# A change to a kernel

A Trainium2 kernel in raw Bass. Each change is traced through the code before it is run; then its result is given, and at the end why.

## The inputs

From the reference program:

~~~python
kernel_name = 'mk_conv_attn_hybrid_d4_conv_nchw128_r2_2c6f0f'
~~~

The reference program's inputs, by name, type and shape:

~~~text
x: float32 [8, 64, 32, 32]
L0_conv_w_theta: float32 [32, 64]
L0_conv_w_phi: float32 [32, 64]
L0_conv_w_g: float32 [32, 64]
L0_conv_w_last: float32 [64, 32]
L1_conv_w_d: float32 [64, 64, 9]
L1_conv_b_d: float32 [64]
L1_conv_w_u: float32 [64, 64, 9]
L1_conv_b_u: float32 [64]
L1_conv_w_r: float32 [64, 64, 9]
L1_conv_b_r: float32 [64]
L1_conv_w_l: float32 [64, 64, 9]
L1_conv_b_l: float32 [64]
L2_attn_Wq: float32 [512, 64]
L2_attn_Wk: float32 [512, 64]
L2_attn_Wv: float32 [512, 64]
L2_attn_Wu: float32 [64, 512]
L2_attn_bu: float32 [64]
L2_ffn_sigma: float32 [16]
L2_ffn_phi: float32 [2048, 16]
L2_ffn_M_u: float32 [4, 3, 64, 64]
L2_ffn_M_phi_plus: float32 [4, 16, 64, 64]
L2_ffn_M_phi_minus: float32 [4, 16, 64, 64]
L2_ffn_log_weights: float32 [4]
L2_ffn_gumbel: float32 [4]
L3_attn_Wq: float32 [64, 64]
L3_attn_bq: float32 [64]
L3_attn_Wk: float32 [64, 64]
L3_attn_bk: float32 [64]
L3_attn_Wv: float32 [64, 64]
L3_attn_bv: float32 [64]
L3_attn_Wo: float32 [64, 64]
L3_attn_bo: float32 [64]
L3_ffn_gate_w: float32 [32, 64]
L3_ffn_gate_b: float32 [32]
L3_ffn_weight1: float32 [32, 65, 256]
L3_ffn_weight2: float32 [32, 257, 64]
~~~

## The kernel

This version passes the check below. Parts that the changes do not touch are left out, as marked.

~~~python
import numpy as np
from contextlib import ExitStack
import concourse.bass as bass
from concourse import mybir
from concourse.alu_op_type import AluOpType as ALU
F32 = mybir.dt.float32
BF16 = mybir.dt.bfloat16
F16 = mybir.dt.float16
ACT = mybir.ActivationFunctionType
AX = mybir.AxisListType
ds = bass.ds
B, C, H, W = 8, 64, 32, 32
T = H * W
P = 2 * C
G = B // 2
HALF = (slice(0, C), slice(C, P))
BANK = 512
TAPS = 9
PAIRS = W // 2
PADP = 2
ROWP = PAIRS + 2 * PADP
SHIFTS = 2 * PADP + 1
class Memory:
# ... lines 24 to 32 left out
def setup_stage(nc, m, ins):
    with ExitStack() as ctx:
        sb, pb, sem = open_pools(nc, ctx)
        x_in, w_in, ident_ok, zeroed, const_ok = sem("x_in"), sem("w_in"), sem("ident_ok"), sem("pads_zeroed"), sem("const_ok")
        with nc.Block() as block:
# ... lines 38 to 40 left out
            def _(sp):
                load_x(sp, 0)
                sp.dma_start(m.w_g[:, :], ins["L0_conv_w_g"]).then_inc(w_in, 16)
                sp.dma_start(m.w_last[:, :], ins["L0_conv_w_last"]).then_inc(w_in, 16)
                sp.wait_ge(x_in, 32)
            @block.scalar
            def _(act):
                load_x(act, 1)
                act.dma_start(m.w_theta[:, :], ins["L0_conv_w_theta"]).then_inc(w_in, 16)
                act.dma_start(m.w_phi[:, :], ins["L0_conv_w_phi"]).then_inc(w_in, 16)
                act.wait_ge(w_in, 64)
            @block.gpsimd
            def _(pool):
                nc.gpsimd.memset(m.ident[:, :], 0.0).then_inc(zeroed, 1)
                nc.gpsimd.memset(m.average[:, :], 0.0).then_inc(zeroed, 1)
                pool.wait_ge(zeroed, 2)
                nc.gpsimd.affine_select(out=m.ident[:, :], in_=m.ident[:, :], compare_op=ALU.not_equal, fill=1.0,
                                        base=0, pattern=[[-1, P]], channel_multiplier=1).then_inc(ident_ok, 1)
                nc.gpsimd.memset(m.rows[:, :, :, :], 0.0).then_inc(zeroed, 1)
                for t in (m.lin_q[:, :], m.lin_kv[:, :, :], m.lin_o[:, :]):
                    nc.gpsimd.memset(t, 0.0).then_inc(zeroed, 1)
                pool.wait_ge(zeroed, 6)
                for p in range(2):
                    nc.gpsimd.memset(m.average[HALF[p], p * C:(p + 1) * C], 1.0 / C).then_inc(const_ok, 1)
            @block.vector
            def _(dve):
                nc.vector.memset(m.eps[:, :], 1e-5)
                nc.vector.memset(m.win_qk[:, :, :], 0.0)
                nc.vector.memset(m.win_vo[:, :, :], 0.0)
                dve.wait_ge(ident_ok, 1)
                dve.wait_ge(const_ok, 2)
                nc.vector.tensor_tensor(m.centre[:, :], m.ident[:, :], m.average[:, :], ALU.subtract)
                nc.vector.tensor_copy(m.ident_bf[:, :], m.ident[:, :])
def nonlocal_stage(nc, m, extra):
# ... lines 75 to 78 left out
    with ExitStack() as ctx:
# ... lines 80 to 100 left out
        s_score, s_max, s_exp, s_tr, s_ta, s_td, s_pv, s_inv, s_wide, s_scale, s_mul, s_add = (sem("nl_" + n) for n in (
            "scores", "max", "probs", "turned", "turned_act", "turned_dve", "out", "inv", "wide", "scale_taken", "scaled", "added"))
# ... lines 103 to 106 left out
        with nc.Block() as block:
            @block.gpsimd
            def _(pool):
                nc.gpsimd.memset(qk_w[:, :], 0.0).then_inc(fused_c, 1)
                nc.gpsimd.memset(zo_w[:, :], 0.0).then_inc(fused_c, 1)
                pool.wait_ge(fused_c, 2)
                for par in range(2):
                    for p in range(2):
                        nc.gpsimd.tensor_copy(
                            m.rows[HALF[par], :, p::2, PADP:PADP + PAIRS].rearrange("c h g q -> c g h q"),
                            m.x[HALF[p], :, :].rearrange("c g (h q a) -> c g h q a", h=H, a=2)[:, :, :, :, par]).then_inc(placed, 1)
                        pool.wait_ge(placed, 2 * par + p + 1)
                nc.gpsimd.memset(m.cols[:, :, :, :], 0.0)
            @block.tensor
            def _(pe):
# ... lines 122 to 143 left out
                def score(g, i):
                    pe.wait_ge(s_exp, g * NB + (i + 1))
                    p, j, par = i // 8, (i // 2) % 4, i % 2
                    q = qg[HALF[p], 256 * j + par:256 * (j + 1):2]
# ... lines 148 to 158 left out
                def attend(g, n):
# ... lines 160 to 164 left out
                    for k in range(KT):
                        for par in range(2):
                            nc.tensor.matmul(out_ps[HALF[par], :], vg[:, k, p * C:(p + 1) * C], probs_t[(2 * n + par) % 4][:, k, :], start=(k == 0), stop=(k == KT - 1),
                                             skip_group_check=True)
                    pe.wait_ge(s_wide, g * NR + (n + 1))
                    for par in range(2):
                        mm = nc.tensor.matmul(scale_ps[HALF[par], :], wide[n % 2][:, par, :], m.ident[:, :], start=True, stop=True)
# ... lines 172 to 190 left out
            def _(act):
# ... lines 192 to 195 left out
                nc.scalar.copy(xg[:, :], m.x[:, 0, :]).then_inc(xg_ok, 1)
# ... lines 197 to 210 left out
                def body(g, more):
                    for i in range(NB):
                        take(g, i)
                        if i == 0:
                            act.wait_ge(s_pv, g * NR + 2)
                            nc.scalar.copy(vg[:, :, :], values[:, ds(g * KT, KT), :]).then_inc(vg_ok, 1)
                        for ahead in (i + 1, i + 2) if i % 2 else ():
                            if ahead == NB - 1 and more:
                                act.wait_ge(s_score, g * NB + NB)
                                nc.scalar.copy(xg[:, :], m.x_flat[:, ds(g * T + T, T)]).then_inc(xg_ok, 1)
                            if ahead < NB:
                                exp(g, ahead)
                            elif more:
                                exp(g + 1, ahead - NB)
# ... lines 225 to 228 left out
            def _(dve):
# ... lines 230 to 263 left out
                def add(g, n):
                    p, j = n // 4, n % 4
                    dve.wait_ge(s_mul, g * NR + (n + 2))
                    dst = m.rows[:, 8 * j:8 * j + 8, ds(2 * g + p, 1), PADP:PADP + PAIRS]
                    nc.vector.tensor_tensor(dst, scaled[:, :].rearrange("p (h a q) -> p h a q", h=8, a=1), dst, ALU.add).then_inc(s_add, 1)
                def body(g, more):
                    for i in range(NB):
                        if i % 2 == 0 and i:
                            scale(g, i // 2 - 1)
                        take(g, i)
                        if i % 2:
                            spread(g, i // 2)
                        elif i:
                            add(g, i // 2 - 1)
                        if i + 2 < NB:
                            row_max(g, i + 2)
                            if more and i + 3 == NB:
                                nc.vector.tensor_copy(qg[:, :], later[:, ds(g * T + T, T)]).then_inc(qg_ok, 1)
                        elif more:
                            row_max(g + 1, i + 2 - NB)
                    scale(g, NR - 1)
                    add(g, NR - 1)
                row_max(0, 0)
                row_max(0, 1)
                dve.wait_ge(placed, 4)
# ... lines 289 to 295 stand in the diff
        sb, pb, sem = open_pools(nc, ctx)
        conv = [pb(f"conv{tag}{k}", [P, BANK])[:, 0:B * PAIRS].rearrange("p (b q) -> p b q", q=PAIRS) for k in range(2)]
# ... lines 298 to 303 stand in the diff
                for odd in range(2):
                    step(k * 2 + odd, odd, first)
# ... lines 306 to 313 stand in the diff
                def step(n, odd, wn):
                    pe.wait_ge(fetch_ok, n)
                    if not isinstance(n, int):
                        pe.wait_ge(line_ok, n - 1)
                    nc.tensor.matmul(conv[odd][:, :, :], m.ident[:, :], added[odd][:, :, :], start=True, stop=False)
                    pe.wait_ge(line_ok, n)
                    for s in range(SHIFTS):
                        mm = nc.tensor.matmul(conv[odd][:, :, :], m.toeplitz[:, wn, s, :], running[1 - odd][:, :, s:s + PAIRS],
                                              start=False, stop=(s == SHIFTS - 1))
                    mm.then_inc(conv_ok, 1)
                steps(pe, step)
            @block.vector
            def _(dve):
# ... lines 327 to 396 stand in the diff
    AHEAD = 3
    with ExitStack() as ctx:
        sb, pb, sem = open_pools(nc, ctx)
        square = [sb(f"square{tag}{k}", [P, 2 * TP, C]) for k in range(2)]
        var, dev, inv = (sb(f"{n}{tag}", [P, N, 2 * TP]) for n in ("var", "dev", "inv"))
        scaled = [sb(f"scaled{tag}{k}", [P, 2 * TP, C]) for k in range(2)]
        centred = [pb(f"centred{tag}{k}", [P, 2 * TP, C]) for k in range(AHEAD + 1)]
        back = [pb(f"back{tag}{k}", [P, BANK]) for k in range(2)]
        cen_ok, sq_ok, var_ok, dev_ok, inv_ok, scaled_ok, back_ok, out_ok = (sem(n + tag) for n in (
            "centred_ready", "square_ready", "var_ready", "dev_ready", "inv_ready", "scaled_ready", "turned_back", "normed_ready"))
        with nc.Block() as block:
            @block.tensor
            def _(pe):
                def centre(u):
                    if u > AHEAD:
                        pe.wait_ge(scaled_ok, u - AHEAD)
                    for j in range(TP):
                        mm = nc.tensor.matmul(centred[u % (AHEAD + 1)][:, 2 * j:2 * j + 2, :].rearrange("p a c -> p (a c)"),
                                              m.x_flat[:, u * BANK + j * P:u * BANK + (j + 1) * P], m.centre[:, :], start=True, stop=True)
                    mm.then_inc(cen_ok, 1)
                for u in range(AHEAD):
                    centre(u)
                for u in range(N):
                    if u + AHEAD < N:
                        centre(u + AHEAD)
                    pe.wait_ge(scaled_ok, u + 1)
                    if u >= 2:
                        pe.wait_ge(out_ok, u - 1)
                    for j in range(TP):
                        mm = nc.tensor.transpose(back[u % 2][:, j * P:(j + 1) * P], scaled[u % 2][:, 2 * j:2 * j + 2, :].rearrange("p a c -> p (a c)"), m.ident[:, :])
                    mm.then_inc(back_ok, 1)
            @block.scalar
            def _(act):
                for u in range(N + AHEAD):
                    if u < N:
                        act.wait_ge(cen_ok, u + 1)
                        if u >= 2:
                            act.wait_ge(var_ok, u - 1)
                        nc.scalar.activation(square[u % 2][:, :, :], centred[u % (AHEAD + 1)][:, :, :], ACT.Square).then_inc(sq_ok, 1)
                    if 1 <= u <= N:
                        act.wait_ge(var_ok, u)
                        nc.scalar.activation(dev[:, u - 1, :], var[:, u - 1, :], ACT.Sqrt, bias=m.eps[:, 0:1], scale=1.0 / C).then_inc(dev_ok, 1)
                    if u >= AHEAD:
                        act.wait_ge(back_ok, u - AHEAD + 1)
                        nc.scalar.copy(out_piece(u - AHEAD), back[(u - AHEAD) % 2][:, :].rearrange("p (c n) -> p c n", n=P)).then_inc(out_ok, 1)
            @block.vector
            def _(dve):
                for u in range(N + 1):
                    if u < N:
                        dve.wait_ge(sq_ok, u + 1)
                        nc.vector.tensor_reduce(var[:, u, :], square[u % 2][:, :, :], axis=AX.X, op=ALU.add).then_inc(var_ok, 1)
                    if u:
                        dve.wait_ge(dev_ok, u)
                        nc.vector.reciprocal(inv[:, u - 1, :], dev[:, u - 1, :]).then_inc(inv_ok, 1)
                        dve.wait_ge(inv_ok, u)
                        if u > 2:
                            dve.wait_ge(back_ok, u - 2)
                        nc.vector.tensor_tensor(scaled[(u - 1) % 2][:, :, :], centred[(u - 1) % (AHEAD + 1)][:, :, :],
                                                inv[:, u - 1, :].to_broadcast([P, 2 * TP, C]), ALU.mult).then_inc(scaled_ok, 1)
            if extra is not None:
                extra(block, out_ok, N)
HEADS = 8
WINDOW = 32
# ... lines 460 to 465 left out
def window_norm_stage(nc, m, hankel_load=None):
    def piece(u):
        return m.pieces[:, u * NW:(u + 1) * NW, WINDOW:PIECE]
    def history(block, out_ok, n):
        @block.gpsimd
        def _(pool):
            nc.gpsimd.memset(m.pieces[:, ::T // CHUNK, 0:WINDOW], 0.0)
            pool.wait_ge(out_ok, n)
            per = T // CHUNK
            for g in range(G):
                nc.gpsimd.tensor_copy(m.pieces[:, g * per + 1:(g + 1) * per, 0:WINDOW], m.pieces[:, g * per:(g + 1) * per - 1, CHUNK:PIECE])
        if hankel_load is not None:
            @block.sync
            def _(sp):
                hankel_load(nc, m, sp)
    layernorm_stage(nc, m, piece, "w", history)
def window_attention_stage(nc, m):
    HG = HEADS // 4
    NT = HG * NW * 2
    with ExitStack() as ctx:
# ... lines 486 to 498 left out
        (win_ok, q_ok, q_act, q_dve, s_ok, xt_ok, xt_c, sub_ok, p_ok, pt_ok, pt_act, pt_dve, z_ok, max_ok, sum_ok, inv_ok, n_ok,
         zt_c, o_ok, o_c) = (sem("w_" + n) for n in (
             "windows", "queries", "queries_act", "queries_dve", "scores", "xt", "xt_taken", "shifted", "probs", "probs_turned", "pt_act", "pt_dve",
             "heads", "max", "sum", "inv", "normed", "heads_taken", "out", "added"))
        LAST = CHUNKS - 1
        def pipeline(eng, body):
            body(0, 0)
            with eng.Fori(0, (LAST - 2) // 2) as k:
                for odd in (1, 0):
                    body(k * 2 + (2 - odd), odd)
            for i in range(LAST // 2 * 2 - 1, LAST + 1):
                body(i, i % 2)
        def loops(i, d=0):
            return not isinstance(i, int) or 0 <= i + d <= LAST
        with nc.Block() as block:
            @block.gpsimd
            def _(pool):
                def window(i):
                    if not (isinstance(i, int) and i == 0):
                        pool.wait_ge(s_ok, i)
                        pool.wait_ge(xt_ok, i)
                    for p in range(2):
                        c = m.pieces[HALF[p], ds(i, 1), 0:PIECE]
                        for k in range(2):
                            nc.gpsimd.tensor_copy(m.win_x[HALF[p], k::2, p, :],
                                                  c[:, :, k * WINDOW:k * WINDOW + 2 * KEYS].rearrange("p a (w n) -> p (a w) n", n=KEYS)).then_inc(win_ok, 1)
                window(0)
                with pool.Fori(1, CHUNKS) as i:
                    window(i)
            @block.tensor
            def _(pe):
                def query(i):
                    if not (isinstance(i, int) and i == 0):
                        pe.wait_ge(q_dve, i)
                        pe.wait_ge(q_act, i)
                    x = m.pieces[:, ds(i, 1), WINDOW:PIECE].rearrange("p a n -> p (a n)")
# ... lines 535 to 537 left out
                    if not (isinstance(i, int) and i <= 1):
# ... lines 539 to 550 left out
                def scores(i):
# ... lines 552 to 554 left out
                    if not (isinstance(i, int) and i == 0):
# ... lines 556 to 562 left out
                def turn_probs(i):
                    pe.wait_ge(n_ok, i + 1)
                    if not (isinstance(i, int) and i == 0):
# ... lines 566 to 577 left out
                def attend(i, odd):
# ... lines 579 to 581 left out
                    if not (isinstance(i, int) and i == 0):
                        pe.wait_ge(o_c, i)
                    for hg in range(HG):
                        for w in range(NW):
                            mm = nc.tensor.matmul(z_ps[:, hg, w, :], xt[odd][:, w, :], probs_t[:, hg, w, :], start=True, stop=True)
                    mm.then_inc(z_ok, 1)
                def body(i, odd):
# ... lines 589 to 597 left out
                    attend(i, odd)
# ... lines 599 to 605 left out
            def _(act):
                def take_queries(i):
                    act.wait_ge(q_ok, i * 2 + 2)
                    if not (isinstance(i, int) and i == 0):
                        act.wait_ge(s_ok, i)
                    nc.scalar.activation(queries[:, :, 0:4, :], q_ps[:, 0:4, :].rearrange("p h (w n) -> p w h n", w=NW), ACT.Copy).then_inc(q_act, 1)
                def take_windows(i, odd):
                    act.wait_ge(xt_ok, i + 1)
                    if not (isinstance(i, int) and i <= 1):
                        act.wait_ge(z_ok, i - 1)
                    nc.scalar.activation(xt[odd][:, :, :], xt_ps, ACT.Copy).then_inc(xt_c, 1)
                def exps(i):
                    act.wait_ge(sub_ok, (i + 1) * HG)
                    if not (isinstance(i, int) and i == 0):
# ... lines 620 to 624 left out
                def take_heads(i):
                    act.wait_ge(z_ok, i + 1)
                    if not (isinstance(i, int) and i == 0):
                        act.wait_ge(o_ok, i)
                    nc.scalar.activation(heads_t[:, :, :, :], z_ps[:, :, :, :], ACT.Copy).then_inc(zt_c, 1)
                def body(i, odd):
                    take_probs(i)
                    if loops(i, 1):
                        take_windows(i + 1, 1 - odd)
# ... lines 634 to 643 left out
            def _(dve):
                def take_queries(i):
                    dve.wait_ge(q_ok, i * 2 + 1)
                    if not (isinstance(i, int) and i == 0):
                        dve.wait_ge(s_ok, i)
                    nc.vector.tensor_copy(queries[:, :, 4:HEADS, :], q_ps[:, 4:HEADS, :].rearrange("p h (w n) -> p w h n", w=NW)).then_inc(q_dve, 1)
                def shift(i):
# ... lines 651 to 653 left out
                    if not (isinstance(i, int) and i == 0):
# ... lines 655 to 671 left out
                def add(i):
                    dve.wait_ge(o_ok, i + 1)
                    x = m.x_flat[:, ds(i * CHUNK, CHUNK)]
                    nc.vector.scalar_tensor_tensor(out=x, in0=o_ps, scalar=m.win_bias[:, 0:1], in1=x, op0=ALU.add, op1=ALU.add).then_inc(o_c, 1)
                def body(i, odd):
# ... lines 677 to 693 left out
AR = 3
SPAN = 2 * P
SPANS = T // SPAN
PIECES16 = 2
PHI_ROW = SPAN + T
# ... lines 699 to 704 left out
def spectral_stage(nc, m):
    KP = FILTERS // 2
    with ExitStack() as ctx:
# ... lines 708 to 715 left out
        (u_ok, apart_ok, ut_hi, ut_ok, ut_c, f_ok, f_act, f_dve, mk_ok, mix_ok, ar_ok, o_c, zero, first_ok) = (sem("st_" + n) for n in (
            "u", "apart", "ut_high", "ut", "ut_taken", "filtered", "taken_act", "taken_dve", "mix_in", "mixed", "ar_done", "added", "zeroed", "first"))
        def out_of(lo, cnt, par):
            half, first = lo // (T // 2), lo % (T // 2) // 2
            return o_ps[HALF[par], half, :, first:first + cnt // 2]
# ... lines 721 to 724 left out
        with nc.Block() as block:
            @block.gpsimd
            def _(pool):
                with pool.Fori(0, G) as g:
                    pool.wait_ge(ar_ok, g + 1)
                    nc.gpsimd.tensor_copy(u[:, ::-1], m.normed[:, ds(g * (T // 128), T // 128), :].rearrange("p n t -> p (n t)")).then_inc(u_ok, 1)
            @block.tensor
            def _(pe):
# ... lines 733 to 736 left out
                with pe.Fori(0, G) as g:
# ... lines 738 to 740 left out
                    for i in range(SPANS):
                        for par in range(2):
                            first = SPAN * (SPANS - 1 - i) + 1 - par
                            mm = nc.tensor.transpose(f_ps[i // 2][:, (i % 2) * SPAN + par * P:(i % 2) * SPAN + (par + 1) * P],
                                                     u[:, first:first + SPAN - 1:2], m.ident[:, :])
# ... lines 746 to 749 left out
                    for tap in range(AR):
                        if tap == AR - 1:
                            pe.wait_ge(ut_c, g * 2 + 2)
                        for seg, (lo, cnt) in enumerate(SEGMENTS):
                            for par in range(2):
                                first = AR - 1 - tap + lo + par
                                bank = (lo // (T // 2), par)
                                mm = nc.tensor.matmul(out_of(lo, cnt, par), m.ar[:, SCALES - 1 - seg, tap * C:(tap + 1) * C],
                                                      apart[:, :, first:first + cnt - 1:2], start=bank not in opened, stop=False, skip_group_check=True)
                                opened.add(bank)
                    mm.then_inc(ar_ok, 1)
                    def filtered(j, n):
                        for b in range(2):
                            pe.wait_ge(f_act, g * (2 * FILTERS) + j * 4 + (2 * n + b + 1))
                            pe.wait_ge(f_dve, g * (2 * FILTERS) + j * 4 + (2 * n + b + 1))
                            for half in range(2):
                                spans = [i for i in range(SPANS) if i * SPAN < (half + 1) * BANK]
                                for i in spans:
                                    lo = max(half * BANK, i * SPAN)
                                    for hu, hf in PRODUCTS:
                                        mm = nc.tensor.matmul(f_ps[b][:, lo:(half + 1) * BANK], ut[:, hu, b, i, :, :].rearrange("p a c -> p (a c)"),
                                                              m.hankel[:, hf, ds(j * 2 + n, 1), lo - i * SPAN:(half + 1) * BANK - i * SPAN].rearrange("p k t -> p (k t)"),
                                                              start=(i == 0 and (hu, hf) == PRODUCTS[0]), stop=(i == spans[-1] and (hu, hf) == PRODUCTS[-1]))
                            mm.then_inc(f_ok, 1)
                    def mixed(j, n):
# ... lines 775 to 777 left out
                        for seg, (lo, cnt) in enumerate(SEGMENTS):
                            for par in range(2):
                                mm = nc.tensor.matmul(out_of(lo, cnt, par), mixk[n][:, SCALES - 1 - seg, par, :], sums[n][:, :, lo + par:lo + cnt:2],
# ... lines 781 to 788 left out
            def _(act):
                act.sem_inc(f_act, 2)
                act.wait_ge(zero, 1)
                with act.Fori(0, G) as g:
                    act.wait_ge(ar_ok, g + 1)
                    source = m.normed[:, ds(g * (T // 128), T // 128), :].rearrange("p n t -> p (n t)")
                    for b in range(2):
                        nc.scalar.copy(apart[HALF[b], b, AR - 1:], source[HALF[b], :]).then_inc(apart_ok, 1)
                    act.wait_ge(ut_ok, g * 4 + 4)
                    for i in range(2):
                        nc.scalar.copy(tokens(0, i), turned(i)).then_inc(ut_hi, 1)
                    with act.Fori(0, KP) as j:
                        for n in range(2):
                            for b in range(2):
                                act.wait_ge(f_ok, g * (2 * FILTERS) + j * 4 + (2 * n + b + 1))
                                if b == 0:
                                    act.wait_ge(mix_ok, g * FILTERS + j * 2 + (n + 1))
                                nc.scalar.copy(sums[n][HALF[1], b, 1:T], f_ps[b][HALF[1], 0:T - 1]).then_inc(f_act, 1)
            @block.vector
            def _(dve):
                nc.vector.memset(apart[:, :, :], 0.0).then_inc(zero, 1)
                for n in range(2):
                    last = nc.vector.memset(sums[n][HALF[1], :, 0:1], 0.0)
                last.then_inc(first_ok, 1)
                dve.sem_inc(f_dve, 2)
                dve.sem_inc(o_c, 1)
                with dve.Fori(0, G) as g:
# ... lines 816 to 818 left out
                    with dve.Fori(0, KP) as j:
                        for n in range(2):
                            for b in range(2):
                                dve.wait_ge(f_ok, g * (2 * FILTERS) + j * 4 + (2 * n + b + 1))
                                if b == 0:
                                    dve.wait_ge(mix_ok, g * FILTERS + j * 2 + (n + 1))
                                    nc.vector.tensor_copy(mixk[n][:, :, :, :].rearrange("p s a e -> p (s a e)"),
                                                          m.mix[:, ds(j * 2 + n, 1), :, :, :].rearrange("p k s a e -> p (k s a e)")).then_inc(mk_ok, 1)
                                nc.vector.tensor_copy(sums[n][HALF[0], b, :], f_ps[b][HALF[0], :]).then_inc(f_dve, 1)
                    dve.wait_ge(mix_ok, g * FILTERS + (FILTERS + 2))
                    for b in range(2):
                        for par in range(2):
                            x = m.x[HALF[b], ds(g, 1), par::2].rearrange("c g (h n) -> c (g h) n", h=2)
                            last = nc.vector.tensor_tensor(x, o_ps[HALF[par], :, b, :], x, ALU.add)
                    last.then_inc(o_c, 1)
# ... lines 834 to 839 left out
def linear_attention_stage(nc, m):
# ... lines 841 to 844 left out
    with ExitStack() as ctx:
# ... lines 846 to 856 left out
        (kv_ok, kv_c, ke_ok, mn_ok, phi_ok, s_ok, s_c, ksum, q_ok, qe_ok, pq_ok, v_ok, d_ok, h_ok, t_ok, t_c, o_ok, o_c, ones_ok) = (
            sem("l_" + n) for n in ("kv", "kv_taken", "key_exp", "key_min", "phi_k", "sums", "sums_masked", "key_sums", "q", "q_exp", "phi_q", "heads",
                                    "den", "normed", "turned", "turned_taken", "out", "added", "ones"))
        def tiles(u):
            return range(u * HT4, (u + 1) * HT4)
        with nc.Block() as block:
# ... lines 863 to 917 left out
            def _(pool):
                for k in range(2):
                    nc.gpsimd.memset(kv[k][:, :, 2 * P:2 * P + 1], 1.0).then_inc(ones_ok, 1)
                for u in range(UNITS):
                    pool.wait_ge(ke_ok, u + 1)
                    nc.gpsimd.tensor_scalar(key_e[u % 2][:, :, :], key_e[u % 2][:, :, :], 1.0, None, ALU.min).then_inc(mn_ok, 1)
            @block.scalar
            def _(act):
# ... lines 926 to 939 left out
                for g in range(G):
                    if g + 1 < G:
                        exp_queries(g + 1)
                    for n, half in enumerate(HALVES):
# ... lines 944 to 946 left out
                        nc.scalar.copy(heads_t[:, half * BANK:(half + 1) * BANK], s_ps[half][:, :]).then_inc(t_c, 1)
# ... lines 948 to 998 left out
EXPERTS = 32
HIDDEN = 256
HT = HIDDEN // P
TOP = 8
# ... lines 1003 to 1006 left out
def expert_stage(nc, m, ins, out):
    with ExitStack() as ctx:
# ... lines 1009 to 1015 left out
        top = [sb(f"ex_top{q}", [P, TOP]) for q in range(QUADS)]
# ... lines 1017 to 1028 left out
        (g_t, g_c, zeroed, l_ok, x_t, x_c, lg_ok, mx_ok, e_ok, step, keep_ok, k_t, k_c, p_ok, p_c, h_ok, h_c, ht_ok, ht_c, m_ok, m_c, s_t, s_c, o_ok, o_c, done, b_c) = (
            sem("e_" + n) for n in ("gate_turned", "gate_taken", "zeroed", "logits", "x_turned", "x_taken", "lg", "max", "exp", "step", "kept", "kept_turned",
                                    "kept_taken", "pooled", "pooled_taken", "hidden", "gelu", "hidden_turned", "hidden_taken", "made", "made_taken", "spread_turned", "spread", "out", "added", "stored", "b2"))
        with nc.Block() as block:
            @block.sync
            def _(sp):
                for g in range(G):
                    sp.wait_ge(o_c, 2 * g + 2)
                    for p in range(2):
                        sp.dma_start(out[2 * g + p].rearrange("c h w -> c (h w)"), m.x[HALF[p], g, :]).then_inc(done, 16)
                sp.wait_ge(done, 16 * B)
            @block.gpsimd
            def _(pool):
                nc.gpsimd.memset(gate_t[:, :], 0.0).then_inc(zeroed, 1)
                nc.gpsimd.memset(spread[:, :, :], 0.0).then_inc(zeroed, 1)
                nc.gpsimd.memset(pooled[:, :, :], 0.0).then_inc(zeroed, 1)
                pool.wait_ge(zeroed, 3)
                nc.gpsimd.memset(pooled[C:C + 1, :, :], 1.0).then_inc(zeroed, 1)
# ... lines 1047 to 1115 left out
            def _(act):
                def exp(q):
                    act.wait_ge(mx_ok, q + 1)
                    nc.scalar.activation(probs[q][:, :], logits[q][:, :], ACT.Exp, bias=stat[:, q, 0:1], accum_out=stat[:, q, 1:2]).then_inc(e_ok, 1)
                for n in range(2 * G):
                    g, half = n // 2, n % 2
                    if n in EXP_AT:
                        exp(EXP_AT.index(n))
                    act.wait_ge(x_t, n + 1)
                    nc.scalar.copy(xt[:, g, half * 4:half * 4 + 4, :], t_ps[n % 2][:, :].rearrange("p (t c) -> p t c", c=P)).then_inc(x_c, 1)
                for q in range(QUADS):
                    for half in range(2):
                        act.wait_ge(k_t, 2 * q + half + 1)
                        nc.scalar.copy(kept_t[q][:, half * 4:half * 4 + 4, :], t_ps[half][:, :].rearrange("p (t c) -> p t c", c=P)).then_inc(k_c, 1)
                for n in range(2):
                    act.wait_ge(h_ok, n + 1)
                    nc.scalar.activation(hidden[:, 4 * n:4 * n + 4, :], h_ps[n], ACT.Gelu).then_inc(h_c, 1)
            @block.vector
            def _(dve):
# ... lines 1135 to 1145 left out
                for q in range(QUADS):
                    def link(ins_):
                        nonlocal n
                        n += 1
                        ins_.then_inc(step, 1)
                        dve.wait_ge(step, n)
# ... lines 1152 to 1158 left out
                for g in range(G):
                    for p in range(2):
                        b = 2 * g + p
                        src = b_ps[HALF[p], g * P + (b % 4) * EXPERTS:g * P + (b % 4 + 1) * EXPERTS]
                        nc.vector.tensor_copy(pooled[0:C, :, b], src).then_inc(p_c, 1)
# ... lines 1164 to 1172 left out
                for b in range(B):
                    rows = slice((b % 4) * EXPERTS, (b % 4 + 1) * EXPERTS)
                    nc.vector.tensor_copy(spread[rows, b // 2, (b % 2) * C:(b % 2 + 1) * C], a_ps[rows, (b // 4) * C:(b // 4 + 1) * C]).then_inc(s_c, 1)
# ... lines 1176 to 1185 left out
class RawWeights:
    pass
def raw_weights(nc, ctx):
    sb, pb, sem = open_pools(nc, ctx)
    raw = RawWeights()
    raw.conv = sb("conv_raw", [P, 2, C * TAPS])
# ... lines 1192 to 1197 left out
def weight_loads(m, raw, ins, sp):
    def load(dst, src):
        sp.dma_start(dst, src).then_inc(m.w_in, 16)
    def column(name):
        return ins[name].rearrange("(c a) -> c a", a=1)
    def row(name, n):
        return ins[name].rearrange("(a c) -> a c", a=1).to_broadcast([P, n])
    for n, name in enumerate(("d", "u", "r", "l")):
        load(raw.conv[HALF[n // 2], n % 2, :], ins["L1_conv_w_" + name].rearrange("o i k -> o (i k)"))
        for p in range(2):
            load(m.conv_bias[HALF[p], n:n + 1], column("L1_conv_b_" + name))
    load(raw.phi[:, :, :], ins["L2_ffn_phi"][0:T, :].rearrange("(n p) k -> p n k", p=P))
    for dst, n in ((raw.wq, "Wq"), (raw.wk, "Wk"), (raw.wv, "Wv")):
        load(dst[:, :, :], ins["L2_attn_" + n].rearrange("(h e) c -> e h c", h=HEADS))
    load(raw.wu[:, :], ins["L2_attn_Wu"])
    load(raw.sigma[:, 0:1], column("L2_ffn_sigma"))
    load(raw.logits[:, :], row("L2_ffn_log_weights", SCALES))
    load(raw.gumbel[:, :], row("L2_ffn_gumbel", SCALES))
    for p in range(2):
        cols = slice(p * C, (p + 1) * C)
        load(m.win_bias[HALF[p], 0:1], column("L2_attn_bu"))
        load(m.ar[HALF[p], :, :].rearrange("d i (k e) -> d (i k) e", e=C), ins["L2_ffn_M_u"].rearrange("i k d e -> d (i k) e"))
        load(m.lin_q[HALF[p], cols], ins["L3_attn_Wq"])
        load(m.lin_kv[HALF[p], 0, cols], ins["L3_attn_Wk"])
        load(m.lin_kv[HALF[p], 1, cols], ins["L3_attn_Wv"])
        load(m.lin_o[HALF[p], cols], ins["L3_attn_Wo"])
        load(m.lin_bias[HALF[p], 0:1], column("L3_attn_bq"))
        load(m.lin_bias[HALF[p], 1:2], column("L3_attn_bo"))
        load(m.lin_rows[:, 0, cols], row("L3_attn_bk", C))
        load(m.lin_rows[:, 1, cols], row("L3_attn_bv", C))
    load(m.gate[:, :], ins["L3_ffn_gate_w"])
    for q in range(STRIPS):
        load(m.gate_b[q * EXPERTS:(q + 1) * EXPERTS, :], column("L3_ffn_gate_b"))
    load(m.ex_b2[:, :], ins["L3_ffn_weight2"][:, HIDDEN, :])
    for p in range(2):
        for dst, n in ((m.plus, "M_phi_plus"), (m.minus, "M_phi_minus")):
            sp.dma_start(dst[HALF[p], :, :].rearrange("d i (k e) -> d (i k) e", e=C), ins["L2_ffn_" + n].rearrange("i k d e -> d (i k) e")).then_inc(m.mats_in, 16)
def weights_stage(nc, m, raw, phi_rows):
    with ExitStack() as ctx:
# ... lines 1237 to 1249 left out
        (t_ok, t_c, qk_ok, vo_ok, mk, phi_ok, sig_ok, row_ok, exp_ok, step, pstep, diag_ok, gain_ok, pad_ok, turned_ok, taken, rows_out) = (sem("ws_" + n) for n in (
            "wut", "wut_taken", "qk", "vo", "mask_step", "phi_turned", "sigma", "rows", "exp", "pick_step", "phi_step", "diag", "gain",
            "taps_padded", "taps_turned", "taps_taken", "phi_rows_out"))
        with nc.Block() as block:
            @block.sync
            def _(sp):
                sp.wait_ge(row_ok, 3)
                sp.dma_start(phi_rows, phi_t[:, :, :]).then_inc(rows_out, 16)
                sp.wait_ge(rows_out, 16)
            @block.scalar
            def _(act):
                act.wait_ge(m.w_in, 16 * LOADS)
                nc.scalar.activation(raw.sigma[:, 1:2], raw.sigma[:, 0:1], ACT.Sqrt).then_inc(sig_ok, 1)
                act.wait_ge(sig_ok, 1)
                nc.scalar.activation(raw.sigma[:, 0:1], raw.sigma[:, 1:2], ACT.Sqrt).then_inc(sig_ok, 1)
                act.wait_ge(pad_ok, 2)
                for n in range(4):
                    nc.scalar.copy(padded[:, n, 1:NP - 1, :], raw.conv[HALF[n // 2], n % 2, :].rearrange("o (i k) -> o k i", k=TAPS)).then_inc(pad_ok, 1)
                for n in range(4):
                    act.wait_ge(turned_ok, n + 1)
                    nc.scalar.copy(m.toeplitz[:, n, :, :], turned[:, :, :, :].rearrange("p s a c -> p s (a c)")).then_inc(taken, 1)
                act.wait_ge(step, 2)
                nc.scalar.activation(m.soft[:, :], raw.logits[:, :], ACT.Exp, bias=col[:, 0:1], accum_out=col[:, 1:2]).then_inc(exp_ok, 1)
            @block.gpsimd
            def _(pool):
# ... lines 1275 to 1285 left out
                for q in range(P // WINDOW):
                    rows = mask[q * WINDOW:(q + 1) * WINDOW, :]
                    nc.gpsimd.affine_select(out=rows, in_=rows, compare_op=ALU.is_ge, fill=MASKED, base=-1,
                                            pattern=[[1, KEYS]], channel_multiplier=-1).then_inc(mk, 1)
                    pool.wait_ge(mk, 2 * q + 5)
                    nc.gpsimd.affine_select(out=rows, in_=rows, compare_op=ALU.is_ge, fill=MASKED, base=WINDOW,
# ... lines 1292 to 1296 left out
            def _(pe):
# ... lines 1298 to 1309 left out
                for n in range(4):
# ... lines 1311 to 1318 left out
                    for s in range(SHIFTS):
                        for po in range(2):
                            first = 2 * s - po + 1
                            mm = nc.tensor.transpose(turned[:, s, po, :], padded[:, n, first:first + 2, :].rearrange("o t i -> o (t i)"), m.ident[0:C, 0:C])
# ... lines 1323 to 1326 left out
            def _(dve):
# ... lines 1328 to 1332 left out
                def link(ins_):
                    done[0] += 1
                    ins_.then_inc(step, 1)
                    dve.wait_ge(step, done[0])
# ... lines 1337 to 1370 left out
def spectral_mixing(nc, m, block, step):
    @block.gpsimd
    def _(pool):
        done = [0]
        def link(ins_):
            done[0] += 1
            ins_.then_inc(step, 1)
            pool.wait_ge(step, done[0])
# ... lines 1379 to 1401 left out
        for i in range(SCALES):
            for par, op in ((0, ALU.add), (1, ALU.subtract)):
                nc.gpsimd.tensor_tensor(m.mix[:, :, i, par, :], m.plus[:, i, :].rearrange("p (k e) -> p k e", e=C),
                                        m.minus[:, i, :].rearrange("p (k e) -> p k e", e=C), op)
def hankel_load(nc, m, phi_rows, sp):
    for piece in range(PIECES16):
        for k in range(FILTERS):
            src = bass.AP(phi_rows.tensor, (k * PIECES16 + piece) * PHI_ROW + SPAN - 2 * (P - 1), [[2, P], [1, T]])
            sp.dma_start(m.hankel[:, piece, k, :], src).then_inc(m.table_in, 16)
def hybrid_program(nc, ins, out):
    with ExitStack() as whole:
# ... lines 1413 to 1421 left out
        m.lin_q, m.lin_o, m.lin_kv = sb("lin_q", [P, P]), sb("lin_o", [P, P]), sb("lin_kv", [P, 2, P])
        m.lin_bias, m.lin_rows, m.lin_mask = sb("lin_bias", [P, 2]), sb("lin_rows", [P, 2, P]), sb("lin_mask", [P, P])
        m.gate, m.gate_b, m.ex_b2 = sb("gate_w", [EXPERTS, C]), sb("gate_b", [P, 1]), sb("ex_b2", [EXPERTS, C])
        m.w_in, m.mats_in, m.table_in, m.ex_in = sem("weights_in"), sem("mats_in"), sem("table_in"), sem("ex_in")
        phi_rows = nc.dram_tensor("phi_rows", (FILTERS, PIECES16, PHI_ROW), F16).ap()
        with nc.cleanup_on_exit(), ExitStack() as ctx:
            sb, pb, sem = open_pools(nc, ctx)
            m.rows, m.cols = sb("rows", [P, H, B, ROWP]), sb("cols", [P, W, B, ROWP])
            m.toeplitz, m.conv_bias = sb("toeplitz", [P, 4, SHIFTS, P]), sb("conv_bias", [P, 4])
            m.w_theta, m.w_phi, m.w_g = sb("w_theta", [C // 2, C]), sb("w_phi", [C // 2, C]), sb("w_g", [C // 2, C])
            m.w_last = sb("w_last", [C, C // 2])
            m.plus, m.minus = (sb("m_" + n, [P, SCALES, FILTERS * C]) for n in ("plus", "minus"))
            m.soft, m.best, m.pick = sb("pick_soft", [P, SCALES]), sb("pick_best", [P, 1]), sb("pick_weights", [P, 4, SCALES])
            m.gain, m.gains = sb("filter_gain", [P, FILTERS]), sb("filter_gains", [P, 2, SCALES, FILTERS])
            raw = raw_weights(nc, ctx)
            mixing_step = sem("mixing_step")
            def loads(block):
                @block.sync
                def _(sp):
                    weight_loads(m, raw, ins, sp)
# ... lines 1442 to 1451 stand in the diff
            with ExitStack() as filters:
                sb, pb, sem = open_pools(nc, filters)
                m.hankel = sb("hankel", [P, PIECES16, FILTERS, T], F16)
                with ExitStack() as ctx:
                    sb, pb, sem = open_pools(nc, ctx)
                    m.pieces = sb("pieces", [P, CHUNKS, PIECE])
                    window_norm_stage(nc, m, lambda nc, m, sp: hankel_load(nc, m, phi_rows, sp))
                    window_attention_stage(nc, m)
                spectral_norm_stage(nc, m)
                spectral_stage(nc, m)
            with ExitStack() as ctx:
                sb, pb, sem = open_pools(nc, ctx)
                m.ex_w1, m.ex_w2 = sb("ex_w1", [C + 1, EXPERTS, HIDDEN]), sb("ex_w2", [P, EXPERTS, HT, C])
                with nc.Block() as block:
                    @block.sync
                    def _(sp):
                        expert_load(nc, m, ins, sp)
                norm_stage(nc, m, "l")
                linear_attention_stage(nc, m)
                norm_stage(nc, m, "e")
                expert_stage(nc, m, ins, out)
def kernel(**inputs):
# ... lines 1474 to 1481 left out
    out = nc.dram_tensor("out_0", (B, C, H, W), F32, kind="ExternalOutput").ap()
# ... lines 1483 to 1485 left out
~~~

## The check

Each version is built for the chip and then run in the instruction-level simulator with its race detector on. The run must end, and the outputs must be finite and agree with the reference within bounds. A version can fail by a data race, a semaphore race, a deadlock, NaN or inf, wrong values, a read of memory that it has not written, or a refusal by the build. The simulator fills memory that was never written with NaN and refuses most reads of bytes that still belong to an earlier tile. The race detector takes semaphore waits and drains, with what follows from them, as order. Queue order serves between TensorE's matmuls and transposes, except in the row-tile case below; on another engine it does not order a compute instruction's write after an earlier compute instruction's read, whatever the distance. It also counts as data races, when nothing orders them, two engines on one PSUM bank and 32-partition quadrant, reads included; two matmuls from different row tiles of one tiling mode into one bank and quadrant; and two Pool instructions in which different Q7 cores both read or both write the same 16 partitions, the cores being counted from each operand's start partition. A wait on an engine's compute instruction covers its earlier compute instructions. Most reads of SBUF or PSUM bytes last written under another tensor's name are refused, padding included.

## Change 1, to the kernel above

~~~diff
--- before.py
+++ after.py
@@ -289,7 +289,7 @@
                 dve.sem_inc(s_add, 1)
                 blocks(dve, body)
             extra(block)
-def conv_passes(nc, m, grid, first, tag, extra=None):
+def conv_passes(nc, m, lines, first, tag, extra):
     LINES = H
     FWD, BWD = LINES - 1, LINES - 2
     with ExitStack() as ctx:
@@ -298,6 +298,8 @@
         running = [sb(f"running{tag}{k}", [P, B, ROWP]) for k in range(2)]
         added = [sb(f"added{tag}{k}", [P, B, PAIRS]) for k in range(2)]
         fetch_ok, line_ok, conv_ok, saved, padded = (sem(n + tag) for n in ("line_fetched", "line_ready", "conv_ready", "line_saved", "running_padded"))
+        def inner(tile):
+            return tile[:, :, PADP:PADP + PAIRS]
         def steps(eng, step):
             step(1, 1, first)
             with eng.Fori(1, (FWD + 1) // 2) as k:
@@ -306,8 +308,6 @@
             with eng.Fori((FWD + 1) // 2, (FWD + BWD + 1) // 2) as k:
                 for odd in range(2):
                     step(k * 2 + odd, odd, first + 1)
-        def at(line):
-            return grid[:, ds(line, 1), :, PADP:PADP + PAIRS].rearrange("p l b q -> p (l b) q")
         with nc.Block() as block:
             @block.tensor
             def _(pe):
@@ -327,70 +327,91 @@
                 for k in range(2):
                     nc.vector.memset(running[k][:, :, :], 0.0).then_inc(padded, 1)
                 dve.wait_ge(padded, 2)
-                nc.vector.tensor_copy(running[0][:, :, :], grid[:, 0, :, :]).then_inc(line_ok, 1)
+                lines.fetch(nc.vector.tensor_copy, inner(running[0]), 0, 0).then_inc(line_ok, 1)
                 def step(n, odd, wn):
                     if not isinstance(n, int):
                         dve.wait_ge(saved, n - 1)
                     dve.wait_ge(conv_ok, n)
-                    nc.vector.scalar_tensor_tensor(out=running[odd][:, :, PADP:PADP + PAIRS], in0=conv[odd][:, :, :], scalar=m.conv_bias[:, wn:wn + 1],
+                    nc.vector.scalar_tensor_tensor(out=inner(running[odd]), in0=conv[odd][:, :, :], scalar=m.conv_bias[:, wn:wn + 1],
                                                    in1=added[odd][:, :, :], op0=ALU.add, op1=ALU.max).then_inc(line_ok, 1)
                 steps(dve, step)
             @block.scalar
             def _(act):
                 act.sem_inc(saved, 1)
-                def fetch(line, odd):
-                    nc.scalar.copy(added[odd][:, :, :], at(line)).then_inc(fetch_ok, 1)
-                def step(n, odd, line, ahead=None):
+                def fetch(pair, odd, back):
+                    (lines.refetch if back else lines.fetch)(nc.scalar.copy, added[odd][:, :, :], pair, odd).then_inc(fetch_ok, 1)
+                def step(n, odd, pair, back):
                     act.wait_ge(line_ok, n + 1)
-                    nc.scalar.copy(at(line), running[odd][:, :, PADP:PADP + PAIRS]).then_inc(saved, 1)
-                    if isinstance(ahead, int) and ahead >= 2 * TOP - 3:
-                        act.wait_ge(saved, n + 1)
-                    if ahead is not None:
-                        fetch(ahead, odd)
+                    (lines.store if back else lines.keep)(nc.scalar.copy, inner(running[odd]), pair, odd).then_inc(saved, 1)
                 TOP, END = (FWD + 1) // 2, (FWD + BWD + 1) // 2
-                fetch(1, 1)
-                fetch(2, 0)
-                step(1, 1, 1, 3)
+                fetch(0, 1, False)
+                fetch(1, 0, False)
+                step(1, 1, 0, False)
+                fetch(1, 1, False)
                 with act.Fori(1, TOP - 1) as k:
                     for odd in range(2):
-                        step(k * 2 + odd, odd, k * 2 + odd, k * 2 + (odd + 2))
+                        step(k * 2 + odd, odd, k, False)
+                        fetch(k + 1, odd, False)
                 for n in (2 * TOP - 2, 2 * TOP - 1):
-                    step(n, n % 2, n, 2 * FWD - n - 2)
+                    step(n, n % 2, n // 2, False)
+                    act.wait_ge(saved, n + 1)
+                    ahead = 2 * FWD - n - 2
+                    fetch(ahead // 2, ahead % 2, True)
                 with act.Fori(TOP, END - 1) as k:
                     for odd in range(2):
-                        step(k * 2 + odd, odd, k * (-2) + (2 * FWD - odd), k * (-2) + (2 * FWD - 2 - odd))
+                        step(k * 2 + odd, odd, k * (-1) + (FWD - odd), True)
+                        fetch(k * (-1) + (FWD - 1 - odd), odd, True)
                 for n in (2 * END - 2, 2 * END - 1):
-                    step(n, n % 2, 2 * FWD - n)
-            if extra is not None:
-                extra(block)
-def rows_to_cols_stage(nc, m):
-    def move(copy, hp, wp):
-        src = m.rows[HALF[wp], hp::2, :, PADP:PADP + PAIRS].rearrange("c r b q -> c b q r")
-        dst = m.cols[HALF[hp], wp::2, :, PADP:PADP + PAIRS].rearrange("c q b r -> c b q r")
-        copy(dst, src)
-    with nc.Block() as block:
-        @block.vector
-        def _(dve):
-            move(nc.vector.tensor_copy, 0, 1)
-            move(nc.vector.tensor_copy, 1, 0)
-            move(nc.vector.tensor_copy, 1, 1)
-        @block.scalar
-        def _(act):
-            move(nc.scalar.copy, 0, 0)
-def cols_to_tokens_stage(nc, m):
-    def move(copy, hp, p):
-        src = m.cols[HALF[hp], :, p::2, PADP:PADP + PAIRS].rearrange("c w g r -> c g r w")
-        dst = m.x[HALF[p], :, :].rearrange("c g (r a w) -> c g r a w", a=2, w=W)[:, :, :, hp, :]
-        copy(dst, src)
-    with nc.Block() as block:
-        @block.vector
-        def _(dve):
-            move(nc.vector.tensor_copy, 0, 1)
-            move(nc.vector.tensor_copy, 1, 0)
-            move(nc.vector.tensor_copy, 1, 1)
-        @block.scalar
-        def _(act):
-            move(nc.scalar.copy, 0, 0)
+                    step(n, n % 2, (2 * FWD - n) // 2, True)
+            extra(block, saved, FWD + 1)
+class RowLines:
+    def __init__(self, m):
+        self.grid = m.rows
+    def at(self, pair, par):
+        return self.grid[:, ds(pair * 2 + par, 1), :, PADP:PADP + PAIRS].rearrange("p l b q -> p (l b) q")
+    def fetch(self, copy, dst, pair, par):
+        return copy(dst, self.at(pair, par))
+    refetch = fetch
+    def keep(self, copy, line, pair, par):
+        return copy(self.at(pair, par), line)
+    store = keep
+class ColumnLines:
+    def __init__(self, m):
+        self.rows, self.cols, self.x = m.rows, m.cols, m.x
+    def at(self, pair, par):
+        return self.cols[:, ds(pair * 2 + par, 1), :, PADP:PADP + PAIRS].rearrange("p l b q -> p (l b) q")
+    def column(self, pair, par, hp):
+        return self.rows[HALF[par], hp::2, :, ds(PADP + pair, 1)].rearrange("c r b a -> c b (r a)")
+    def token(self, pair, par, hp, p):
+        x = self.x[HALF[p], :, :].rearrange("c g (r a w) -> c g r a w", a=2, w=W)
+        return x[:, :, :, hp, ds(pair * 2 + par, 1)].rearrange("c g r w -> c g (r w)")
+    def fetch(self, copy, dst, pair, par):
+        for hp in range(2):
+            last = copy(dst[HALF[hp], :, :], self.column(pair, par, hp))
+        return last
+    def refetch(self, copy, dst, pair, par):
+        return copy(dst, self.at(pair, par))
+    def keep(self, copy, line, pair, par):
+        return copy(self.at(pair, par), line)
+    def store(self, copy, line, pair, par):
+        for hp in range(2):
+            for p in range(2):
+                last = copy(self.token(pair, par, hp, p), line[HALF[hp], p::2, :])
+        return last
+def vertical_passes(nc, m, mixing_step):
+    conv_passes(nc, m, RowLines(m), 0, "v", lambda block, saved, n: spectral_mixing(nc, m, block, mixing_step))
+def horizontal_passes(nc, m):
+    lines = ColumnLines(m)
+    def ends(block, saved, n):
+        @block.gpsimd
+        def _(pool):
+            for hp in range(2):
+                for p in range(2):
+                    src = m.rows[HALF[0], hp::2, p::2, PADP:PADP + 1].rearrange("c r g a -> c g (r a)")
+                    nc.gpsimd.tensor_copy(lines.token(0, 0, hp, p), src)
+            pool.wait_ge(saved, n)
+            lines.store(nc.gpsimd.tensor_copy, lines.at(W // 2 - 1, 1), W // 2 - 1, 1)
+    conv_passes(nc, m, lines, 2, "h", ends)
 def layernorm_stage(nc, m, out_piece, tag, extra=None):
     N = G * T // BANK
     TP = BANK // P
@@ -1442,10 +1463,8 @@
             setup_stage(nc, m, ins)
             nonlocal_stage(nc, m, loads)
             weights_stage(nc, m, raw, phi_rows)
-            conv_passes(nc, m, m.rows, 0, "v", lambda block: spectral_mixing(nc, m, block, mixing_step))
-            rows_to_cols_stage(nc, m)
-            conv_passes(nc, m, m.cols, 2, "h")
-            cols_to_tokens_stage(nc, m)
+            vertical_passes(nc, m, mixing_step)
+            horizontal_passes(nc, m)
         with ExitStack() as late:
             sb, pb, sem = open_pools(nc, late)
             m.normed = sb("normed", [P, G * T // 128, 128])
~~~

### Trace

1. The diff, in order.
- `conv_passes` takes a `lines` object in place of `grid`, and `extra` becomes mandatory. `inner(tile)` is added and `at` is removed.
- DVE's first load of `running[0]` becomes `lines.fetch(..., inner(running[0]), 0, 0)`, still raising `line_ok`.
- ACT's `fetch` and `step` take (pair, odd, back), and the waits on `saved` are rewritten. `extra(block, saved, FWD + 1)` is called.
- `rows_to_cols_stage` and `cols_to_tokens_stage` go. `RowLines`, `ColumnLines`, `vertical_passes` and `horizontal_passes` come.
- `ends` adds Pool copies into `m.x` in the horizontal block. The caller now makes two calls.

2. Numbers: LINES = 32, FWD = 31, BWD = 30, TOP = 16, END = 31. Forward n = 1..31 handles line n; backward n = 32..61 handles line 62 - n, so 30..1. Line 0 is never changed, and line 31 is final after n = 31.

3. Fetch indices. `fetch(0, 1, False)` is line 1 into `added[1]`, and `fetch(1, 0, False)` is line 2 into `added[0]`. After step 1, `fetch(1, 1, False)` is line 3. In the loop, k = 1 gives steps 2, 3 and fetches of lines 4, 5; k = 14 gives steps 28, 29 and fetches of 30, 31. For n = 30, `ahead` = 30, pair 15, par 0; for n = 31, `ahead` = 29, pair 14, par 1. Every buffer parity matches the line's parity.

4. Backward indices. At k = 16, odd 0: n = 32, pair 15, par 0, line 30; fetch pair 14, line 28. Odd 1: n = 33, pair 14, line 29; fetch pair 13, line 27. At k = 20, odd 0: n = 40, pair 11, line 22; fetch line 20. At k = 29, odd 1: n = 59, pair 1, line 3; fetch pair 0, line 1. The last two, n = 60 and 61, use pairs 1 and 0, lines 2 and 1. Fetches number 2 + 1 + 28 + 2 + 28 = 61, so `pe.wait_ge(fetch_ok, 61)` is met.

5. Does splitting one fetch or store into several copies break the counts? `ColumnLines.fetch` returns only the last of two copies, and `store` the last of four, so each call still raises its semaphore once. A wait on that instruction covers the engine's earlier ones. DVE's initial fetch likewise gives `line_ok` = 1 after both halves. Counts hold.

6. Reuse of `added[odd]`: ACT rewrites it after `act.wait_ge(line_ok, n + 1)`. That value comes from DVE's step n, which read `added[odd]` and had waited for `conv_ok` n, hence after PE's reads. For `running[odd]`, DVE at n waits for `saved` n - 1. The initial increment plus steps 1..n-2 make n - 1, so the last copy of ACT step n - 2 is done. This covers all four store copies too, and PE's earlier readers are covered by `conv_ok`.

7. Are ACT's reads of its own earlier writes ordered? Forward row fetches read original lines not yet stored. Forward column fetches read `m.rows`, finished in the preceding Block. Refetch of line 30 follows `act.wait_ge(saved, 31)`, where step 30 brought `saved` to 31. The line 29 refetch follows `saved` 32. All later refetches concern lines stored by n = 31, so the same wait covers them. The Trainium skill warns that a same-engine read after write needs a semaphore on VectorE and measures a ScalarE case; the waits here supply one.

8. Could a vertical store overwrite a line still being fetched? The read of that line raised `fetch_ok`, PE waited for it, then `conv_ok` and `line_ok` lead back to ACT before the store. The chain is closed. Columns going backward write `m.x`, not `cols`, so no such reuse exists there.

9. Shapes and meaning. `rows` puts w parity on the partition half and w // 2 on q. `column(pair, par, hp)` picks `rows[HALF[par], hp::2, :, PADP+pair]`, giving [64, 8, 16] for h = 2r + hp, and `dst[HALF[hp], :, :]` is [64, 8, 16]. For pair 1, par 1 this is w = 3, as the old move gave. `token` is [64, 4, 16] at h = 2r + hp, w = 2*pair + par. `line[HALF[hp], p::2, :]` is [64, 4, 16] with b = 2g + p. Values match `cols_to_tokens_stage`.

10. Unwritten bytes? The pads of `running` are memset and waited for with `padded` 2; only the inner part is then filled. The old full-row copy brought zero pads, so the result is equal. `cols` line 0 is now never written except by the earlier memset; is it read? Refetches go down only to line 1, and Pool reads line 31. Every `m.x` token is written: lines 30..1 by ACT, 0 and 31 by Pool.

11. Pool against the others. For line 0 it reads `rows` column 0, which nobody writes in this Block, with shape [64, 4, 16] on both sides. For line 31 it waits for `saved` 32 = 1 + 31 steps, after the keep at n = 31. All increments of `saved` are ACT's, in one growing count. Pool writes w = 0 and 31 of `m.x`; ACT writes w = 1..30. The bytes are disjoint, though interleaved. `m.x` has no reader here, and the following Block reads it.

12. Q7 cores: do different cores touch the same 16 partitions? All eight new Pool copies cover 64 partitions from 0 or 64 on each operand. Counted from each operand's start, the core at offset 0 always serves 0-15 or 64-79, offset 16 the next, and so on. No pair disagrees, even with input on half 0 and output on half 1. The 128-partition Pool work lies in other Blocks.

13. Legality. The Pool operands are SBUF. ACT and DVE copies across halves keep 64 partitions from 0 or 64, and partitions stay in dim 0. Free patterns are two dims; the r step in `rows` is 2*8*20 = 320 elements. The groupings `(r a)` and `(r w)` join a strided dim with a trailing one of size 1, which describes a single step. `PADP + pair` puts an integer before a loop expression. Neither shows a defect on the printed lines. The PE code and PSUM banks are untouched.

14. The removed stages took two Blocks with them. Vertical's Block end still orders `rows` before horizontal reads, and horizontal's end orders `m.x` before the norm. `spectral_mixing` still receives block and step through the lambda.

15. No fault stands. The riskiest new access is Pool's read of `cols` line 31 beside ACT's work, closed by `pool.wait_ge(saved, n)` with n = 32. Some doubt remains on how the builder takes the trailing size-1 groupings. The forecast is a pass.

Verdict before the run: it passes the check (chance of passing: 80 in 100).

### Result

The version passed the check. It also gave the right result on a Trainium2 chip.

## Why change 1 passed

A near version failed with a data race:

~~~text
RaceCondition: Single-core race (core 0)
READ(rows) without proper synchronization with prior op WRITE(rows) which is Activation instruction #217, but this READ is only synchronized with Activation instructions through #214.
Prior Instruction I-2435 : ACT TensorCopy wait:S[line_readyv]>=31 out=[dt.float32@rows_set+4802:[[5120, 128], [20, 8], [1, 16]]] in=[dt.float32@runningv0_set+2:[[160, 128], [20, 8], [1, 16]]]  update:S[line_savedv]++1
Current Instruction I-2436 : ACT TensorCopy out=[dt.float32@addedv0_set:[[128, 128], [1, 128]]] in=[dt.float32@rows_set+4802:[[5120, 128], [20, 8], [1, 16]]]  update:S[line_fetchedv]++1
~~~

From that version to this one:

~~~diff
--- before.py
+++ after.py
@@ -343,5 +343,5 @@
                 def step(n, odd, pair, back):
                     act.wait_ge(line_ok, n + 1)
-                    (lines.save if back else lines.keep)(nc.scalar.copy, inner(running[odd]), pair, odd).then_inc(saved, 1)
+                    (lines.store if back else lines.keep)(nc.scalar.copy, inner(running[odd]), pair, odd).then_inc(saved, 1)
                 TOP, END = (FWD + 1) // 2, (FWD + BWD + 1) // 2
                 fetch(0, 1, False)
@@ -355,6 +355,5 @@
                 for n in (2 * TOP - 2, 2 * TOP - 1):
                     step(n, n % 2, n // 2, False)
-                    if n == 2 * TOP - 1:
-                        act.wait_ge(saved, n + 1)
+                    act.wait_ge(saved, n + 1)
                     ahead = 2 * FWD - n - 2
                     fetch(ahead // 2, ahead % 2, True)
@@ -376,5 +375,5 @@
     def keep(self, copy, line, pair, par):
         return copy(self.at(pair, par), line)
-    save = keep
+    store = keep
 class ColumnLines:
     def __init__(self, m):
@@ -395,5 +394,5 @@
     def keep(self, copy, line, pair, par):
         return copy(self.at(pair, par), line)
-    def save(self, copy, line, pair, par):
+    def store(self, copy, line, pair, par):
         for hp in range(2):
             for p in range(2):
@@ -412,5 +411,5 @@
                     nc.gpsimd.tensor_copy(lines.token(0, 0, hp, p), src)
             pool.wait_ge(saved, n)
-            lines.save(nc.gpsimd.tensor_copy, lines.at(W // 2 - 1, 1), W // 2 - 1, 1)
+            lines.store(nc.gpsimd.tensor_copy, lines.at(W // 2 - 1, 1), W // 2 - 1, 1)
     conv_passes(nc, m, lines, 2, "h", ends)
 def layernorm_stage(nc, m, out_piece, tag, extra=None):
~~~

The tightest point is the turn from the forward to the backward pass. For `n` = 30, `step(n, n % 2, n // 2, False)` stores line 30 on ACT. `ahead = 2 * FWD - n - 2` is then 30 as well, so the next ACT copy reads the line just written. `act.wait_ge(saved, n + 1)` stands between them: `saved` starts at 1 and steps 1 to 30 bring it to 31. For `n` = 31 the same line waits for 32 before line 29 is read, and that covers every later refetch. The removed code waited at these same two places through `ahead >= 2 * TOP - 3`, which is 29.

The near version waited only under `if n == 2 * TOP - 1:`, which is `n` = 31. Its message names the pair. I-2435 waits for `line_readyv` >= 31 and writes `rows` at offset 4802, and I-2436 reads offset 4802 into `addedv0`. That offset is 30 * 160 + 2, line 30. The read was ordered only through Activation #214, while the write is #217. The deciding rule is in the message and in the check: queue order on ACT does not order this read after the write. The other differing lines only rename `save` to `store`. `ColumnLines` has the same turn in `cols`; its race in the near version is likely, not run.

The trace in hindsight. The forecast was right. Step 7 decided it: it found that line 30 is stored and then refetched, and closed this with `saved` 31, the very wait whose absence failed the near version. Step 8 closed the opposite hazard, and steps 10 to 12 closed Pool's share with `saved` 32 = 1 + 31. Step 15 ranked Pool's read of `cols` line 31 as the riskiest access; the near run shows the turn to be a real risk too, and step 7 had covered it. The pass settles the doubt in steps 13 and 15 about size-1 groupings such as `(r a)` and the index `PADP + pair`: the build takes them. No step rested on left-out lines.

To carry over. When a two-way pass over stored lines has its copies rewritten, compute the store and refetch indices at the turn, and check that a semaphore wait covers every line that one ACT copy writes and a later ACT copy reads.
